# A change to a kernel

A Trainium2 kernel in raw Bass. Each change is traced through the code before it is run; then its result is given, and at the end why.

## The inputs

From the reference program:

~~~python
kernel_name = 'mk_conv_attn_hybrid_d2_conv_nchw256_r2_3d7b80'
~~~

The reference program's inputs, by name, type and shape:

~~~text
x: float32 [4, 128, 32, 32]
L0_conv_gn_scale: float32 [128]
L0_conv_gn_bias: float32 [128]
L0_conv_Wq: float32 [128, 128]
L0_conv_bq: float32 [128]
L0_conv_Wk: float32 [128, 128]
L0_conv_bk: float32 [128]
L0_conv_Wv: float32 [128, 128]
L0_conv_bv: float32 [128]
L0_conv_Wp: float32 [128, 128]
L0_conv_bp: float32 [128]
L1_attn_W_qkv: float32 [128, 384]
L1_attn_W_out: float32 [128, 128]
L1_attn_b_out: float32 [128]
L1_ffn_router_w: float32 [8, 128]
L1_ffn_w1: float32 [8, 128, 128]
L1_ffn_b1: float32 [8, 128]
L1_ffn_w2: float32 [8, 128, 128]
L1_ffn_b2: float32 [8, 128]
~~~

## The kernel

This version passes the check below. Parts that the changes do not touch are left out, as marked.

~~~python
from contextlib import ExitStack
import concourse.bass as bass
from concourse import mybir
FP32 = mybir.dt.float32
FP32R = mybir.dt.float32r
ALU = mybir.AluOpType
ACT = mybir.ActivationFunctionType
AX = mybir.AxisListType
B, C, T = 4, 128, 1024
GROUP = C // 32
HEADS, HEAD = 4, 32
E = 8
P = 128
BANK = 512
TILES = T // P
QUAD = BANK // P
HALVES = T // BANK
SCALE = float(C) ** -0.5
GN_EPS, LN_EPS = 1e-6, 1e-5
SETUP_UNITS = ["gn_mean", "gn_var", "wvT", "wpv", "bias_o"]
ATTENTION = dict(
    qk=["q0", "q1", "k0", "k1"], v=["v0", "v1"], xT=["xT0", "xT1"],
    T=[[f"T{i}a", f"T{i}b"] for i in range(TILES)],
)
LINEAR = dict(u=["u0", "u1"], kT=["kT0", "kT1"], p=["p0", "p1"])
ROUTING = dict(o=["o0", "o1"], w=["w0", "w1"], lg=["lg0", "lg1"], z=["z0", "z1"], c=["c0", "c1"])
def attention_units(linear, routing):
    T, L, R = ATTENTION["T"], linear, routing
    return (
        T[6] * L + ["ctx"] * R + ["q0"] + T[7] * L + ["m2"] * R + ["q1", "k0"] + ["m3"] * R + ["k1"]
        + ["PV1"] * L + ROUTING["o"] * R + ["OT1"] * L + ATTENTION["v"]
        + ["gn_mean", "l1qT", "routerT", "b1T", "gn_var"] * (not L) + T[0]
        + T[1] + ATTENTION["xT"]
        + ROUTING["w"] * R + T[2]
# ... lines 35 to 49 stand in the diff
        self.banks, self.before = banks, before
    def bank(self, unit):
        return self.banks[unit][0]
    def earlier(self, unit):
        bank, n = self.banks[unit]
        return self.before[bank] + n
def place_of(units, before, first=0, wide=None):
    count, found, turn = list(before), {}, first
    for n, unit in enumerate(units):
        if wide is not None and n >= wide:
            turn %= 2
        shared = unit == "OT1" and wide is None
        bank = found["PV1"][0] if shared else turn % 4
        found[unit] = (bank, count[bank] - before[bank])
        count[bank] += 1
        turn += not shared
    return Place(found, before), count, turn
ORDER = {}
def conv_attention_moe(nc, x, gn_scale, gn_bias, wq, bq, wk, bk, wv, bv, wp, bp,
                       w_qkv, w_out, b_out, router, w1, b1, w2, b2, out):
    ORDER.clear()
    SETUP, before, turn = place_of(SETUP_UNITS, [0] * 4)
    FIRST, before, turn = place_of(attention_units(0, 0), before, turn)
    SECOND, before, turn = place_of(attention_units(1, 0), before, turn)
    LOOP, after_one, after_turn = place_of(attention_units(1, 1), before, turn)
    assert after_turn % 4 == turn % 4
    loops = [n - k for n, k in zip(after_one, before)]
    def loop_place(b):
        return Place(LOOP.banks, [n + (b - 2) * k for n, k in zip(before, loops)])
    TAIL, tail_end, turn = place_of(TAIL_UNITS, [n + (B - 2) * k for n, k in zip(before, loops)],
                                    turn, TAIL_UNITS.index("OT1"))
    END, _, _ = place_of(END_UNITS, tail_end, turn, 0)
    def y_place(m):
        return Place({"y0": (2, 0), "y1": (3, 0)}, [tail_end[k] + m for k in range(4)])
    scratch_z = nc.dram_tensor("scratch_z", (B * HALVES, C, BANK), FP32).ap()
# ... lines 85 to 87 left out
    ctx = ExitStack()
    with ctx:
        def sb(name, shape, dt=FP32):
            return ctx.enter_context(nc.sbuf_tensor(name, shape, dt))
        def sem(name):
            return ctx.enter_context(nc.semaphore(name))
# ... lines 94 to 113 left out
        h_f = sb("h_f", [C, T])
        h_hi, h_lo = sb("h_hi", [C, T], FP32R), sb("h_lo", [C, T], FP32R)
# ... lines 116 to 144 left out
        lg = sb("lg", [P, TILES, E])
# ... lines 146 to 156 left out
        hs_hi = [m[:, n * BANK:(n + 1) * BANK] for m in (h_hi, q_hi) for n in range(2)]
        hs_lo = [m[:, n * BANK:(n + 1) * BANK] for m in (h_lo, q_lo) for n in range(2)]
        x_of = [xb, gel, hs, out_s]
        zT_early, cT_early = out_s[:, :], z_in[0:2 * E, :]
        zT_late, cT_late = xb[:, :], h_f[0:2 * E, :]
        scores = ctx.enter_context(nc.psum_tensor("scores", [P, 4, BANK], FP32))
        ring = ctx.enter_context(nc.psum_tensor("ring", [P, 4, BANK], FP32))
# ... lines 164 to 181 left out
        h_hi_made, h_lo_made = sem("h_hi_made"), sem("h_lo_made")
# ... lines 183 to 189 left out
        u_hi_made, m3_hi_made, w_hi_made = sem("u_hi_made"), sem("m3_hi_made"), sem("w_hi_made")
# ... lines 191 to 204 left out
        block = ctx.enter_context(nc.Block())
# ... lines 206 to 230 left out
        def half(m, n):
            return m[:, n * BANK:(n + 1) * BANK]
        @block.sync
        def _(sp):
            passed[sp] = passed_sp
            sp.dma_start(half(xb, 0), x_v[0, :, 0:BANK]).then_inc(ld_x[0], 16)
# ... lines 237 to 271 left out
            def load_routed(m, h):
# ... lines 273 to 276 left out
                sp.dma_start(half(z_in, h), scratch_z[m * HALVES + h]).then_inc(z_loaded[h], 16)
# ... lines 278 to 291 left out
            def result(m, h, more):
                wait_drained(sp, y_place(m), f"y{h}")
                apart(sp)
                sp.dma_start(out_v[m, :, h * BANK:(h + 1) * BANK], half(out_s, h)).then_inc(stored[h], 16)
# ... lines 296 to 314 left out
        def _(pool):
# ... lines 316 to 344 left out
            def norm_x(b):
                affine_of(b)
                pool.tensor_scalar(h_f[:, :], xb[:, :], affine[:, 0:1], affine[:, 1:2], ALU.mult, ALU.add)
                pool.tensor_scalar(h_hi[:, :], xb[:, :], affine[:, 0:1], affine[:, 1:2],
# ... lines 349 to 351 left out
                for n in range(HALVES):
                    pool.tensor_tensor(half(h_lo, n), half(h_f, n), half(h_hi, n).bitcast(FP32), ALU.subtract
                                       ).then_inc(h_lo_made, 1)
# ... lines 355 to 385 left out
            for n in range(HALVES):
                pool.tensor_scalar(half(h_f, n), half(xb, n), gmul[:, 0:1], gadd[:, 0:1],
# ... lines 388 to 406 left out
            for n, (name, raw, hi, lo) in enumerate((("w1", w1_raw, w1_hi, w1_lo),
# ... lines 408 to 411 left out
                pool.tensor_tensor(lo[:, :], raw, hi[:, :].bitcast(FP32), ALU.subtract
# ... lines 413 to 437 left out
        def _(act):
            act.dma_start(half(xb, 1), x_v[0, :, BANK:T]).then_inc(ld_x0b, 16)
# ... lines 440 to 442 left out
            def split_first():
                for n in range(HALVES):
                    act.wait_ge(h_half, n + 1)
                    act.activation(half(h_hi, n), half(h_f, n), ACT.Copy).then_inc(h_hi_made, 1)
            def project(place, unit, hi, bias):
                wait_filled(act, place, unit)
                act.activation(half(hi, int(unit[1])), ps(place, unit), ACT.Identity, bias=bias
                               ).then_inc(qk_hi_made, 1)
            def project_v(place):
                for n in range(HALVES):
                    wait_filled(act, place, f"v{n}")
                    act.activation(half(v_hi, n), ps(place, f"v{n}"), ACT.Copy).then_inc(v_hi_made, 1)
# ... lines 455 to 462 left out
            def take_o(place, g):
                wait_filled(act, place, f"PV{g}")
                act.activation(o_s[:, :], ps(place, f"PV{g}"), ACT.Copy).then_inc(drained[place.bank(f"PV{g}")], 1)
# ... lines 466 to 471 left out
            def turn_normed(place, kind, hi, made):
                for n in range(HALVES):
                    wait_filled(act, place, f"{kind}{n}")
                    act.activation(hi[n], ps(place, f"{kind}{n}"), ACT.Copy).then_inc(made, 1)
            def key_softmax(place, lb):
                act.wait_ge(k_max, lb + 1)
                for n in range(HALVES):
                    act.activation(half(p1, n), ps(place, f"kT{n}"), ACT.Exp, bias=kst[:, 2:3],
                                   accum_out=kst[:, 4 + n:5 + n]).then_inc(drained[place.bank(f"kT{n}")], 1)
            def turn_keys(place):
                for n in range(HALVES):
                    unit = f"p{n}"
                    wait_filled(act, place, unit)
                    act.activation(p1T[:, n * QUAD:(n + 1) * QUAD, :], as_tiles(ps(place, unit)), ACT.Copy
                                   ).then_inc(drained[place.bank(unit)], 1)
            def take_m3(place):
                wait_filled(act, place, "m3")
                act.activation(m3_hi[:, :], tile(ps(place, "m3"), 0), ACT.Copy).then_inc(m3_hi_made, 1)
            def take_logits(place):
                for n in range(HALVES):
                    unit = f"lg{n}"
                    wait_filled(act, place, unit)
                    act.activation(half(lgT, n), ps(place, unit)[0:E, :], ACT.Copy
                                   ).then_inc(drained[place.bank(unit)], 1)
            def route_exp(place, lb):
                wait_drained(act, place, "lT")
                act.activation(rt[:, 1, :, :], rt[:, 0, :, :], ACT.Exp).then_inc(r_exp, 1)
            def turn_z(place, lc, zT):
                act.wait_ge(z_stored, lc * 16 + 16)
                for n in range(HALVES):
                    unit = f"z{n}"
                    wait_filled(act, place, unit)
                    act.activation(half(zT, n), ps(place, unit), ACT.Copy).then_inc(drained[place.bank(unit)], 1)
            def w_halves(lb):
                return [wT_hi[:, bass.ds(lb * T + n * BANK, BANK)] for n in range(HALVES)]
            uT_halves = [half(uT_hi, n) for n in range(HALVES)]
            def batch(place, b, la, lc):
                if la is not None:
                    turn_probs(place, 6)
                else:
                    split_first()
                project(place, "q0", q_hi, bqs_c)
                if la is not None:
                    turn_probs(place, 7)
                project(place, "q1", q_hi, bqs_c)
                project(place, "k0", k_hi, bk_c)
# ... lines 518 to 526 stand in the diff
                    softmax(b, 1)
                turn_probs(place, 0)
                turn_probs(place, 1)
                softmax(b, 2)
                if la is not None:
                    wait_drained(act, place, "OT1")
                turn_x(place)
                act.sem_inc(xb_read, 1)
                if la is None:
                    for i in range(2, QUAD):
                        turn_probs(place, i)
                        softmax(b, i + 1)
                else:
                    if lc is not None:
                        turn_normed(place, "w", w_halves(lc), w_hi_made)
                    softmax(b, 3)
                    turn_probs(place, 2)
                    if lc is not None:
                        take_logits(place)
                    turn_probs(place, 3)
                    softmax(b, 4)
                    turn_normed(place, "u", uT_halves, u_hi_made)
                if lc is not None:
                    turn_z(place, lc, zT_early)
                softmax(b, 5)
                if lc is not None:
                    route_exp(place, lc)
                if la is not None:
                    key_softmax(place, la)
                take_o(place, 0)
                turn_probs(place, 4)
                if la is not None:
                    turn_keys(place)
                softmax(b, 6)
                turn_probs(place, 5)
# ... lines 562 to 566 left out
            def gelu(m, s):
# ... lines 568 to 570 left out
                act.activation(half(gel, s % 2), scores[:, s % 2, :], ACT.Gelu, bias=b1_c[:, s % E:s % E + 1]
                               ).then_inc(e_gelu, 1)
            def high(m, s):
# ... lines 574 to 576 left out
                act.activation(hs_hi[s % 4], half(hs, s % 2), ACT.Copy).then_inc(e_hi, 1)
# ... lines 578 to 588 left out
            linear_and_routing = gathered(
                (TAIL_AT["m3"], lambda: take_m3(TAIL)),
                (TAIL_AT["PV"] + 3, lambda: take_o(TAIL, 1)),
                (TAIL_AT["w"], lambda: turn_normed(TAIL, "w", w_halves(lc), w_hi_made)),
                (TAIL_AT["lg"], lambda: take_logits(TAIL)),
                (TAIL_AT["u"], lambda: turn_normed(TAIL, "u", uT_halves, u_hi_made)),
                (TAIL_AT["z"], lambda: turn_z(TAIL, lc, zT_late)),
                (TAIL_AT["kT"] + 1, lambda: route_exp(TAIL, lc)),
                (TAIL_AT["kT"] + 1, lambda: key_softmax(TAIL, la)),
                (TAIL_AT["p"], lambda: turn_keys(TAIL)),
                (END_AT["m3"], lambda: take_m3(END)),
                (END_AT["w"], lambda: turn_normed(END, "w", w_halves(la), w_hi_made)),
                (END_AT["lg"], lambda: take_logits(END)),
                (END_AT["z"], lambda: turn_z(END, la, zT_late)),
                (END_AT["z"] + 1, lambda: route_exp(END, la)),
# ... lines 604 to 610 left out
        def _(dve):
# ... lines 612 to 616 left out
                dve.wait_ge(dve_chain, made[0])
            linked = {}
            def link(chain, lb, ins):
                n, per_batch = linked.get(chain, 0) + 1, dict(linear=LINEAR_CHAIN, routing=ROUTING_CHAIN)[chain]
                linked[chain] = n % per_batch
                signal = dict(linear=linear_chain, routing=routing_chain)[chain]
                ins.then_inc(signal, 1)
                dve.wait_ge(signal, lb * per_batch + n)
            def group_stats(b):
                for n in range(HALVES):
                    dve.wait_ge(ld_x0b if (b, n) == (0, 1) else ld_x[b], 16)
                    last = dve.bn_stats(gst[:, b, n, :], half(x_of[b], n))
                after(last)
            def channel_means(b0, nb):
                for b in range(b0, b0 + nb):
                    last = dve.bn_aggr(gmv[:, b, :], gst[:, b, :, :])
                last.then_inc(gn_mv, 1)
            def group_deviation(place, b0, nb):
                mean, dev = gsum[:, 0, b0:b0 + nb], gsum[:, 1, b0:b0 + nb]
                wait_filled(dve, place, "gn_mean")
                dve.tensor_copy(mean, ps(place, "gn_mean")[:, 0:nb]).then_inc(drained[place.bank("gn_mean")], 1)
                wait_drained(dve, place, "gn_mean")
                after(dve.tensor_tensor(dev, gmv[:, b0:b0 + nb, 0], mean, ALU.subtract))
                after(dve.tensor_tensor(dev, dev, dev, ALU.mult))
                dve.tensor_tensor(dev, dev, gmv[:, b0:b0 + nb, 1], ALU.add).then_inc(gn_mv, 1)
            def group_variance(place, b0, nb):
                wait_filled(dve, place, "gn_var")
                dve.tensor_copy(gsum[:, 2, b0:b0 + nb], ps(place, "gn_var")[:, 0:nb]
                                ).then_inc(drained[place.bank("gn_var")], 1)
            def group_affine(n, b0, nb):
                dve.wait_ge(gn_rstd, n)
                after(dve.tensor_scalar(gmul[:, b0:b0 + nb], gsum[:, 3, b0:b0 + nb], gs_c, None, ALU.mult))
                after(dve.tensor_tensor(gadd[:, b0:b0 + nb], gsum[:, 0, b0:b0 + nb], gmul[:, b0:b0 + nb], ALU.mult))
                dve.tensor_scalar(gadd[:, b0:b0 + nb], gadd[:, b0:b0 + nb], -1.0, gb_c, ALU.mult, ALU.add
                                  ).then_inc(gn_made, 1)
# ... lines 652 to 657 stand in the diff
            channel_means(0, 1)
            dve.wait_ge(ld_w["wq"], 16)
            after(dve.tensor_scalar(wq_sc, wq_raw, SCALE, None, ALU.mult))
            split(wq_sc, wq_hi[:, :], wq_lo[:, :])
            group_deviation(SETUP, 0, 1)
            group_variance(SETUP, 0, 1)
            dve.wait_ge(ld_w["wk"], 16)
            split(wk_raw, wk_hi[:, :], wk_lo[:, :])
            dve.wait_ge(ld_w["gn"], 32)
            group_affine(1, 0, 1)
            dve.wait_ge(ld_w["cols"], 64)
# ... lines 669 to 674 stand in the diff
                              ).then_inc(drained[SETUP.bank("wpv")], 1)
            wait_filled(dve, SETUP, "bias_o")
            dve.tensor_tensor(bias_o, ps(SETUP, "bias_o")[:, 0:1], bp_c, ALU.add
                              ).then_inc(drained[SETUP.bank("bias_o")], 1)
            def setup_rest():
                wait_filled(dve, FIRST, "l1qT")
                dve.tensor_copy(l1qT[:, :], tile(ps(FIRST, "l1qT"), 0)).then_inc(drained[FIRST.bank("l1qT")], 1)
                wait_filled(dve, FIRST, "routerT")
                after(dve.tensor_copy(rt_hi[:, 0:E], ps(FIRST, "routerT")[:, 0:E]))
                dve.tensor_tensor(rt_lo[:, 0:E], ps(FIRST, "routerT")[:, 0:E], rt_hi[:, 0:E].bitcast(FP32),
                                  ALU.subtract).then_inc(drained[FIRST.bank("routerT")], 1)
                wait_filled(dve, FIRST, "b1T")
# ... lines 687 to 697 stand in the diff
                                  ).then_inc(drained[place.bank(unit)], 1)
            def project(place, b, unit, hi, lo, bias):
                n = int(unit[1])
                dve.wait_ge(qk_hi_made, b * 4 + ATTENTION["qk"].index(unit) + 1)
                dve.scalar_tensor_tensor(out=half(lo, n), in0=ps(place, unit), scalar=bias,
                                         in1=half(hi, n).bitcast(FP32), op0=ALU.add, op1=ALU.subtract
                                         ).then_inc(drained[place.bank(unit)], 1)
            def project_v(place, b):
                for n in range(HALVES):
                    low(place, f"v{n}", half(v_hi, n), half(v_lo, n), v_hi_made, b * HALVES + n + 1)
            def row_maximum(b, i):
                dve.wait_ge(s_made, b * TILES + i + 1)
                dve.tensor_reduce(row_max[:, i:i + 1], scores[:, 2 * (i % 2):2 * (i % 2) + 2, :].rearrange("p a t -> p (a t)"),
                                  AX.X, ALU.max, negate=True).then_inc(s_max, 1)
            def turn_probs(place, b, i):
                for n, unit in enumerate((f"T{i}a", f"T{i}b")):
                    dve.wait_ge(p_hi_made, b * (2 * TILES) + 2 * i + n + 1)
                    dve.tensor_tensor(tile_group(pT_lo, n, i), as_tiles(ps(place, unit)),
                                      tile_group(pT_hi, n, i).bitcast(FP32), ALU.subtract
                                      ).then_inc(drained[place.bank(unit)], 1)
            def residual(place, b, g):
                dve.wait_ge(s_exp, b * TILES + (g + 1) * QUAD)
                dve.reciprocal(row_sum[:, 1, g * QUAD:(g + 1) * QUAD], row_sum[:, 0, g * QUAD:(g + 1) * QUAD]
                               ).then_inc(r_made, 1)
                dve.wait_ge(r_made, b * 2 + g + 1)
                if g == 0:
                    wait_drained(dve, place, "xT0")
                    wait_drained(dve, place, "xT1")
                wait_filled(dve, place, f"OT{g}")
                for j in range(QUAD):
                    i = g * QUAD + j
                    last = dve.scalar_tensor_tensor(out=t1[:, i, :], in0=tile(ps(place, f"OT{g}"), j),
                                                    scalar=row_sum[:, 1, i:i + 1], in1=xT[:, i, :],
                                                    op0=ALU.mult, op1=ALU.add)
                last.then_inc(drained[place.bank(f"OT{g}")], 1)
# ... lines 733 to 740 left out
            def norm1_stats(place, lb):
                wait_drained(dve, place, "OT1")
                norm_stats(0, lb, t1)
            def turn_normed(place, kind, hi, lo, made, lb):
                for n in range(HALVES):
                    low(place, f"{kind}{n}", hi[n], lo[n], made, lb * HALVES + n + 1)
            def key_maximum(place, lb):
                for n in range(HALVES):
                    wait_filled(dve, place, f"kT{n}")
                    last = dve.tensor_reduce(kst[:, n:n + 1], ps(place, f"kT{n}"), AX.X, ALU.max, negate=True)
# ... lines 751 to 760 left out
            def take_g(place):
                take(place, "g", gT_s[:, :])
                wait_drained(dve, place, "g")
                dve.sem_inc(g_made, 1)
            def take_ctx(place):
                wait_filled(dve, place, "ctx")
                dve.scalar_tensor_tensor(out=ctx_s[:, :], in0=tile(ps(place, "ctx"), 0), scalar=kst[:, 7:8],
                                         in1=head_mask[:, :], op0=ALU.mult, op1=ALU.mult
                                         ).then_inc(drained[place.bank("ctx")], 1)
            def take_m3(place, lb):
                low(place, "m3", m3_hi[:, :], m3_lo[:, :], m3_hi_made, lb + 1)
# ... lines 772 to 782 left out
            def turn_comb(place, lc, cT):
                dve.wait_ge(c_stored, lc * 16 + 16)
                for n in range(HALVES):
                    unit = f"c{n}"
                    wait_filled(dve, place, unit)
                    dve.tensor_copy(half(cT, n), ps(place, unit)[0:2 * E, :]).then_inc(drained[place.bank(unit)], 1)
# ... lines 789 to 791 left out
            def route(place, lc):
# ... lines 793 to 795 left out
                def less_top():
                    wait_filled(dve, place, "lT")
                    logits = ps(place, "lT")[:, 0:TILES * E].rearrange("p (j e) -> p j e", e=E)
                    link("routing", lc, red(top, logits, AX.X, ALU.max, negate=True))
                    tt(less, logits, over(top), ALU.add).then_inc(drained[place.bank("lT")], 1)
                def part_a():
                    wait_drained(dve, place, "lT")
                    link("routing", lc, dve.tensor_scalar(one, less, 0.0, None, ALU.is_equal))
                    link("routing", lc, tt(one, one, falling_b, ALU.mult))
                    link("routing", lc, red(k1, one, AX.X, ALU.max))
                    link("routing", lc, tt(one, one, over(k1), ALU.is_equal))
                    link("routing", lc, stt(out=left, in0=one, scalar=-3e38, in1=less, op0=ALU.mult, op1=ALU.add))
                def part_b():
                    link("routing", lc, red(second, left, AX.X, ALU.max))
                    link("routing", lc, tt(two, left, over(second), ALU.is_equal))
                    link("routing", lc, tt(two, two, falling_b, ALU.mult))
                    link("routing", lc, red(k2, two, AX.X, ALU.max))
                    link("routing", lc, tt(two, two, over(k2), ALU.is_equal))
                    dve.wait_ge(r_exp, lc + 1)
                    red(total, ex, AX.X, ALU.add)
                    link("routing", lc, tt(one, one, two, ALU.add))
                def part_c():
                    link("routing", lc, tt(one, one, ex, ALU.mult))
                    link("routing", lc, red(both, one, AX.X, ALU.add))
                    link("routing", lc, stt(out=both, in0=total, scalar=1e-12, in1=both, op0=ALU.mult, op1=ALU.max))
                    link("routing", lc, dve.reciprocal(both, both))
                    link("routing", lc, tt(one, one, over(both), ALU.mult))
                    dve.tensor_copy(comb[:, :, 0:E].bitcast(FP32R), one).then_inc(share_hi, 1)
                    dve.wait_ge(share_hi, lc + 1)
                    tt(comb[:, :, E:2 * E], one, comb[:, :, 0:E], ALU.subtract).then_inc(c_made, 1)
                return less_top, part_a, part_b, part_c
            def w_halves(w, lb):
                return [w[:, bass.ds(lb * T + n * BANK, BANK)] for n in range(HALVES)]
            uT_halves = [[half(m, n) for n in range(HALVES)] for m in (uT_hi, uT_lo)]
            def batch(place, b, la, lc):
                if lc is not None:
                    route_less, route_a, route_b, route_c = route(place, lc)
                    take_ctx(place)
# ... lines 834 to 840 stand in the diff
                if lc is not None:
                    take(place, "m2", m2T_s[:, :])
                if la is not None:
                    turn_probs(place, la, 7)
                project(place, b, "q1", q_hi, q_lo, bqs_c)
                project(place, b, "k0", k_hi, k_lo, bk_c)
                if lc is not None:
                    take_m3(place, lc)
                project(place, b, "k1", k_hi, k_lo, bk_c)
                if la is None:
                    group_stats(B - 1)
                    channel_means(1, B - 1)
                if lc is not None:
                    take_out(place, lc)
                    norm2_stats(place, lc)
                row_maximum(b, 0)
                if la is None:
                    project_v(place, b)
                    group_deviation(place, 1, B - 1)
                row_maximum(b, 1)
                if la is not None:
                    residual(place, la, 1)
                    project_v(place, b)
                else:
                    setup_rest()
# ... lines 866 to 876 stand in the diff
                turn_probs(place, b, 2)
                row_maximum(b, 4)
                turn_probs(place, b, 3)
                if la is not None:
                    turn_normed(place, "u", uT_halves[0], uT_halves[1], u_hi_made, la)
                if lc is not None:
                    route_less()
                row_maximum(b, 5)
                if lc is not None:
                    route_a()
                if la is not None:
                    key_maximum(place, la)
                if lc is not None:
                    route_b()
                    route_c()
                if la is not None:
                    key_sums(place, la)
                turn_probs(place, b, 4)
                row_maximum(b, 6)
                if lc is not None:
                    turn_comb(place, lc, cT_early)
# ... lines 898 to 909 stand in the diff
                batch(loop_place(b), b, b - 1, b - 2)
            def weigh(m, s):
                dve.wait_ge(e_gelu, m * (2 * E) + s + 1)
                if not (first_batch(m) and s < 2):
                    dve.wait_ge(e_hi, m * (2 * E) + s - 1)
                    dve.wait_ge(e_lo, m * (2 * E) + s - 1)
                dve.tensor_tensor(half(hs, s % 2), half(gel, s % 2), scores[:, 2 + s % 2, :], ALU.mult
                                  ).then_inc(e_mul, 1)
            def lower(m, s):
                dve.wait_ge(e_hi, m * (2 * E) + s + 1)
                if not (first_batch(m) and s < 4):
                    dve.wait_ge(e_y, m * (2 * E) + s - 3)
                dve.tensor_tensor(hs_lo[s % 4], half(hs, s % 2), hs_hi[s % 4].bitcast(FP32),
                                  ALU.subtract).then_inc(e_lo, 1)
            def result(m, h):
                place = y_place(m)
                dve.wait_ge(e_y, m * (2 * E) + (h + 1) * E)
                dve.wait_ge(z_loaded[h], m * 16 + 16)
                if not first_batch(m):
                    dve.wait_ge(stored[h], m * 16)
                dve.tensor_tensor(half(out_s, h), ps(place, f"y{h}"), half(z_in, h), ALU.add
                                  ).then_inc(drained[place.bank(f"y{h}")], 1)
            def experts(m, between):
                for s in range(2 * E):
                    weigh(m, s)
                    if s > 0:
                        lower(m, s - 1)
                    elif not first_batch(m):
                        lower(m - 1, 2 * E - 1)
                    if s == 3 and not first_batch(m):
                        result(m - 1, 1)
                    if s == E + 3:
                        result(m, 0)
                    between_steps(between, m, s)
            la, lc = B - 1, B - 2
            take_ctx(TAIL)
            turn_probs(TAIL, la, 6)
            take(TAIL, "m2", m2T_s[:, :])
            turn_probs(TAIL, la, 7)
            routes, last_routes = route(TAIL, lc), route(END, la)
            linear_and_routing = gathered(
                (TAIL_AT["m3"], lambda: take_m3(TAIL, lc)),
                (TAIL_AT["o"], lambda: take_out(TAIL, lc)),
                (TAIL_AT["o"], lambda: norm2_stats(TAIL, lc)),
# ... lines 954 to 962 stand in the diff
                (TAIL_AT["kT"] + 3, routes[3]),
                (TAIL_AT["g"], lambda: take_g(TAIL)),
                (TAIL_AT["c"], lambda: turn_comb(TAIL, lc, cT_late)),
                (END_AT["ctx"], lambda: take_ctx(END)),
                (END_AT["m2"], lambda: take(END, "m2", m2T_s[:, :])),
                (END_AT["m3"], lambda: take_m3(END, la)),
                (END_AT["o"], lambda: take_out(END, la)),
                (END_AT["o"], lambda: norm2_stats(END, la)),
                (END_AT["w"], lambda: turn_normed(END, "w", w_halves(wT_hi, la), w_halves(wT_lo, la), w_hi_made, la)),
                (END_AT["lT"], last_routes[0]),
                (END_AT["lT"], last_routes[1]),
                (END_AT["lT"] + 2, last_routes[2]),
                (END_AT["lT"] + 3, last_routes[3]),
                (END_AT["c"], lambda: turn_comb(END, la, cT_late)),
            )
            experts(0, linear_and_routing)
            experts(1, linear_and_routing)
            with dve.Fori(2, B) as m:
                experts(m, {})
            lower(B - 1, 2 * E - 1)
            result(B - 1, 1)
        @block.tensor
        def _(pe):
            passed[pe] = passed_pe
            def open_unit(place, unit):
                if not (isinstance(place.earlier(unit), int) and place.earlier(unit) == 0):
                    pe.wait_ge(drained[place.bank(unit)], place.earlier(unit))
                ORDER.setdefault(place, []).append(unit)
                return ps(place, unit)
            def fill(place, unit, ins):
                ins.then_inc(filled[place.bank(unit)], 1)
            def product3(dst, left, right, start=True, stop=True):
                (lh, ll), (rh, rl) = left, right
                pe.matmul(dst, lh, rh, start=start, stop=False)
                pe.matmul(dst, lh, rl, start=False, stop=False)
# ... lines 998 to 1025 left out
            def project(place, b, unit, hi, lo):
                n = int(unit[1])
                pe.wait_ge(h_lo_made, b * HALVES + n + 1)
                whole(place, unit, (hi[:, :], lo[:, :]), (half(h_hi, n), half(h_lo, n)))
            def project_v(place):
                for n in range(HALVES):
                    dst = open_unit(place, f"v{n}")
                    for j in range(QUAD):
                        i = n * QUAD + j
                        last = product3(tile(dst, j), (tile(h_hi, i), tile(h_lo, i)), (wpv_hi[:, :], wpv_lo[:, :]))
                    fill(place, f"v{n}", last)
            def score(b, i):
                if not (isinstance(b, int) and b == 0 and i < 2):
                    pe.wait_ge(s_exp, b * TILES + i - 1)
                for n in range(HALVES):
                    last = product3(scores[:, 2 * (i % 2) + n, :], (tile(q_hi, i), tile(q_lo, i)),
                                    (half(k_hi, n), half(k_lo, n)))
# ... lines 1043 to 1047 left out
            def attend(place, g, k0, k1):
                unit = f"PV{g}"
# ... lines 1050 to 1061 left out
            def turn_o(place, g):
                wait_drained(pe, place, f"PV{g}")
                turn(place, f"OT{g}", [tile(o_s, j) for j in range(QUAD)])
# ... lines 1065 to 1074 left out
            def keys(place):
                for n in range(HALVES):
                    wait_drained(pe, place, f"u{n}")
                    whole(place, f"kT{n}", (l1k_hi[:, :], l1k_lo[:, :]), (half(uT_hi, n), half(uT_lo, n)))
            def turn_keys(place):
                for n in range(HALVES):
                    wait_drained(pe, place, f"kT{n}")
                    turn(place, f"p{n}", [tile(p1, n * QUAD + j) for j in range(QUAD)])
            def gather_keys(place):
                wait_drained(pe, place, "p0")
                wait_drained(pe, place, "p1")
                dst = open_unit(place, "g")
                for j in range(TILES):
                    last = pe.matmul(dst[:, 0:C], u[:, j, :], p1T[:, j, :], start=j == 0, stop=j == TILES - 1)
                fill(place, "g", last)
            def context(place, lb):
                pe.wait_ge(g_made, lb + 1)
                small(place, "ctx", C, gT_s[:, :], wqkv_s[:, 2 * C:3 * C])
            def merge2(place):
                wait_drained(pe, place, "ctx")
                small(place, "m2", C, ctx_s[:, :], l1qT[:, :])
            def merge3(place):
                wait_drained(pe, place, "m2")
                small(place, "m3", C, m2T_s[:, :], wout_s[:, :])
            def linear_out(place):
                wait_drained(pe, place, "m3")
# ... lines 1101 to 1112 left out
            def logits(place, lb):
                for n in range(HALVES):
                    wait_drained(pe, place, f"w{n}")
                    whole(place, f"lg{n}", (rt_hi[:, :], rt_lo[:, :]), w_of(lb, n))
            def turn_logits(place):
                wait_drained(pe, place, "lg0")
                wait_drained(pe, place, "lg1")
                dst = open_unit(place, "lT")
# ... lines 1121 to 1123 left out
                fill(place, "lT", last)
# ... lines 1125 to 1132 left out
            def batch(place, b, la, lc):
# ... lines 1134 to 1162 left out
                    project_v(place)
                if la is None:
                    pe.wait_ge(ld_w["qkv"], 16)
                    turn(place, "l1qT", [wqkv_s[:, 0:C]])
                    pe.wait_ge(ld_w["rows8"], 32)
                    turn(place, "routerT", [rows8[:, 0, :]], rows=E)
                    turn(place, "b1T", [rows8[:, 1, :]], rows=E)
                    group_variances(place, 2, 1, B - 1)
                turn_probs(place, b, 0)
                score(b, 2)
                turn_probs(place, b, 1)
                turn_x(place, b)
                score(b, 3)
                if lc is not None:
                    turn_w(place, lc)
                turn_probs(place, b, 2)
                score(b, 4)
                if lc is not None:
                    logits(place, lc)
                turn_probs(place, b, 3)
                if la is not None:
                    turn_u(place, la)
                score(b, 5)
                if lc is not None:
                    turn_logits(place)
                if lc is not None:
                    turn_z(place, lc)
                if la is not None:
                    keys(place)
                attend(place, 0, 0, TILES)
                turn_probs(place, b, 4)
                score(b, 6)
                if la is not None:
                    turn_keys(place)
                if lc is not None:
# ... lines 1198 to 1206 stand in the diff
                batch(loop_place(b), b, b - 1, b - 2)
            def hidden(m, s):
                h, e = s // E, s % E
                if first_batch(m) and s < 2:
                    pe.wait_ge(s_exp, B * TILES)
                else:
                    pe.wait_ge(e_gelu, m * (2 * E) + s - 1)
                    pe.wait_ge(e_mul, m * (2 * E) + s - 1)
                product3(scores[:, s % 2, :], (tile(w1_hi, e), tile(w1_lo, e)), w_of(m, h))
                pe.wait_ge(c_loaded[h], m * 16 + 16)
                pe.matmul(scores[:, 2 + s % 2, :], pick[:, e, :], cb_in[:, h, :], start=True, stop=True
                          ).then_inc(e_h, 1)
            def outward(m, s):
                h, e = s // E, s % E
                place = y_place(m)
                dst = ps(place, f"y{h}")
                if e == 0:
                    open_unit(place, f"y{h}")
                    pe.matmul(dst, b2_hi[:, :], cb_in[:, h, :], start=True, stop=False)
                    pe.matmul(dst, b2_lo[:, :], cb_in[:, h, :], start=False, stop=False)
                pe.wait_ge(e_lo, m * (2 * E) + s + 1)
                last = product3(dst, (tile(w2_hi, e), tile(w2_lo, e)), (hs_hi[s % 4], hs_lo[s % 4]),
                                start=False, stop=e == E - 1)
                last.then_inc(e_y, 1)
            def experts(m, between):
                for s in range(2 * E):
                    hidden(m, s)
                    if s >= 3:
                        outward(m, s - 3)
                    elif not first_batch(m):
                        outward(m - 1, 2 * E + s - 3)
                    between_steps(between, m, s)
            la, lc = B - 1, B - 2
            turn_probs(TAIL, la, 6)
            context(TAIL, lc)
# ... lines 1242 to 1245 left out
            linear_and_routing = gathered(
                (TAIL_AT["m3"], lambda: merge3(TAIL)),
                *((TAIL_AT["PV"] + n, lambda n=n: attend(TAIL, 1, 2 * n, 2 * n + 2)) for n in range(4)),
                (TAIL_AT["o"], lambda: linear_out(TAIL)),
                (TAIL_AT["OT"], lambda: turn_o(TAIL, 1)),
                (TAIL_AT["w"], lambda: turn_w(TAIL, lc)),
                (TAIL_AT["lg"], lambda: logits(TAIL, lc)),
                (TAIL_AT["u"], lambda: turn_u(TAIL, la)),
                (TAIL_AT["lT"], lambda: turn_logits(TAIL)),
                (TAIL_AT["z"], lambda: turn_z(TAIL, lc)),
                (TAIL_AT["kT"], lambda: keys(TAIL)),
                (TAIL_AT["p"], lambda: turn_keys(TAIL)),
                (TAIL_AT["g"], lambda: gather_keys(TAIL)),
                (TAIL_AT["c"], lambda: turn_comb(TAIL, lc)),
                (END_AT["ctx"], lambda: context(END, la)),
                (END_AT["m2"], lambda: merge2(END)),
                (END_AT["m3"], lambda: merge3(END)),
                (END_AT["o"], lambda: linear_out(END)),
                (END_AT["w"], lambda: turn_w(END, la)),
                (END_AT["lg"], lambda: logits(END, la)),
                (END_AT["lT"], lambda: turn_logits(END)),
                (END_AT["z"], lambda: turn_z(END, la)),
                (END_AT["c"], lambda: turn_comb(END, la)),
# ... lines 1269 to 1296 left out
~~~

## The check

Each version is built for the chip and then run in the instruction-level simulator with its race detector on. The run must end, and the outputs must be finite and agree with the reference within bounds. A version can fail by a data race, a semaphore race, a deadlock, NaN or inf, wrong values, a read of memory that it has not written, or a refusal by the build. The simulator fills memory that was never written with NaN and refuses most reads of bytes that still belong to an earlier tile.

## Change 1, to the kernel above

~~~diff
--- before.py
+++ after.py
@@ -35,15 +35,15 @@
         + ROUTING["lg"] * R + T[3] + LINEAR["u"] * L
         + ["lT"] * R + ROUTING["z"] * R + LINEAR["kT"] * L + ["PV0"] + T[4]
         + LINEAR["p"] * L + ROUTING["c"] * R + T[5]
-        + ["OT0"] + ["g"] * L
+        + ["g"] * L + ["OT0"]
     )
 TAIL_UNITS = (ATTENTION["T"][6] + ["ctx"] + ATTENTION["T"][7] + ["m2", "m3", "PV1"] + ROUTING["o"]
               + ["OT1"] + ROUTING["w"] + ROUTING["lg"] + LINEAR["u"] + ["lT"] + ROUTING["z"]
               + LINEAR["kT"] + LINEAR["p"] + ["g"] + ROUTING["c"])
 END_UNITS = (["ctx", "m2", "m3"] + ROUTING["o"] + ROUTING["w"] + ROUTING["lg"] + ["lT"]
              + ROUTING["z"] + ROUTING["c"])
-TAIL_AT = dict(m3=0, o=1, PV=1, OT=6, w=7, lg=9, u=9, lT=10, z=10, kT=11, p=14, g=15, c=16)
-END_AT = dict(ctx=16, m2=17, m3=18, o=19, w=23, lg=24, lT=25, z=25, c=30)
+TAIL_AT = dict(m3=0, o=1, PV=1, OT=6, w=7, lg=9, u=10, lT=10, z=10, kT=12, p=15, g=16, c=17)
+END_AT = dict(ctx=17, m2=18, m3=19, o=20, w=24, lg=25, lT=26, z=26, c=31)
 LINEAR_CHAIN, ROUTING_CHAIN = 5, 17
 class Place:
     def __init__(self, banks, before):
@@ -518,9 +518,10 @@
                 if lc is not None:
                     take_m3(place)
                 project(place, "k1", k_hi, bk_c)
+                if la is not None:
+                    take_o(place, 1)
                 softmax(b, 0)
                 if la is not None:
-                    take_o(place, 1)
                     softmax(b, 1)
                 project_v(place)
                 if la is None:
@@ -652,6 +653,11 @@
             def split(raw, hi, lo):
                 after(dve.tensor_copy(hi, raw))
                 dve.tensor_tensor(lo, raw, hi.bitcast(FP32), ALU.subtract).then_inc(setup_made, 1)
+            def low_first():
+                for n in range(HALVES):
+                    dve.wait_ge(h_hi_made, n + 1)
+                    dve.tensor_tensor(half(h_lo, n), half(h_f, n), half(h_hi, n).bitcast(FP32), ALU.subtract
+                                      ).then_inc(h_lo_made, 1)
             dve.memset(rt_hi[:, :].bitcast(FP32), 0.0)
             dve.memset(rt_lo[:, :].bitcast(FP32), 0.0)
             group_stats(0)
@@ -669,6 +675,7 @@
             dve.tensor_scalar(bqs_c, bq_c, SCALE, None, ALU.mult).then_inc(setup_made, 1)
             wait_filled(dve, SETUP, "wvT")
             dve.tensor_copy(wvT[:, :], tile(ps(SETUP, "wvT"), 0)).then_inc(drained[SETUP.bank("wvT")], 1)
+            low_first()
             wait_filled(dve, SETUP, "wpv")
             after(dve.tensor_copy(wpv_hi[:, :], tile(ps(SETUP, "wpv"), 0)))
             dve.tensor_tensor(wpv_lo[:, :], tile(ps(SETUP, "wpv"), 0), wpv_hi[:, :].bitcast(FP32), ALU.subtract
@@ -687,11 +694,6 @@
                 dve.tensor_copy(b1_c[:, :], ps(FIRST, "b1T")[:, 0:E]).then_inc(drained[FIRST.bank("b1T")], 1)
                 dve.wait_ge(ld_w["qkv"], 16)
                 split(wqkv_s[:, C:2 * C], l1k_hi[:, :], l1k_lo[:, :])
-            def low_first():
-                for n in range(HALVES):
-                    dve.wait_ge(h_hi_made, n + 1)
-                    dve.tensor_tensor(half(h_lo, n), half(h_f, n), half(h_hi, n).bitcast(FP32), ALU.subtract
-                                      ).then_inc(h_lo_made, 1)
             def low(place, unit, hi, lo, made, count):
                 dve.wait_ge(made, count)
                 dve.tensor_tensor(lo, ps(place, unit)[:, 0:lo.shape[-1]], hi.bitcast(FP32), ALU.subtract
@@ -834,7 +836,6 @@
                 if la is not None:
                     turn_probs(place, la, 6)
                 else:
-                    low_first()
                     for n in range(1, B - 1):
                         group_stats(n)
                 project(place, b, "q0", q_hi, q_lo, bqs_c)
@@ -866,11 +867,11 @@
                     group_variance(place, 1, B - 1)
                 turn_probs(place, b, 0)
                 row_maximum(b, 2)
-                if la is not None:
-                    norm1_stats(place, la)
                 if la is None:
                     group_affine(2, 1, B - 1)
                 turn_probs(place, b, 1)
+                if la is not None:
+                    norm1_stats(place, la)
                 row_maximum(b, 3)
                 if lc is not None:
                     turn_normed(place, "w", w_halves(wT_hi, lc), w_halves(wT_lo, lc), w_hi_made, lc)
@@ -898,12 +899,12 @@
                 turn_probs(place, b, 5)
                 row_maximum(b, 7)
                 if la is not None:
+                    take_g(place)
+                if la is not None:
                     dve.wait_ge(t1b_made, la + 1)
                 else:
                     dve.wait_ge(experts_split, 3)
                 residual(place, b, 0)
-                if la is not None:
-                    take_g(place)
             batch(FIRST, 0, None, None)
             batch(SECOND, 1, 0, None)
             with dve.Fori(2, B) as b:
@@ -954,9 +955,9 @@
                 (TAIL_AT["OT"], lambda: residual(TAIL, la, 1)),
                 (TAIL_AT["OT"], lambda: norm1_stats(TAIL, la)),
                 (TAIL_AT["w"], lambda: turn_normed(TAIL, "w", w_halves(wT_hi, lc), w_halves(wT_lo, lc), w_hi_made, lc)),
+                (TAIL_AT["u"], lambda: turn_normed(TAIL, "u", uT_halves[0], uT_halves[1], u_hi_made, la)),
                 (TAIL_AT["lT"], routes[0]),
                 (TAIL_AT["lT"], routes[1]),
-                (TAIL_AT["u"], lambda: turn_normed(TAIL, "u", uT_halves[0], uT_halves[1], u_hi_made, la)),
                 (TAIL_AT["kT"], lambda: key_maximum(TAIL, la)),
                 (TAIL_AT["kT"] + 2, routes[2]),
                 (TAIL_AT["kT"] + 2, lambda: key_sums(TAIL, la)),
@@ -1198,9 +1199,9 @@
                     turn_comb(place, lc)
                 turn_probs(place, b, 5)
                 score(b, 7)
+                if la is not None:
+                    gather_keys(place)
                 turn_o(place, 0)
-                if la is not None:
-                    gather_keys(place)
             batch(FIRST, 0, None, None)
             batch(SECOND, 1, 0, None)
             with pe.Fori(2, B) as b:
~~~

### Trace

1. The hunks, in order.
- `attention_units`: `g` now precedes `OT0`, which swaps their ring banks.
- `TAIL_AT`/`END_AT`: `u` goes 9→10, `kT` 11→12, `p`, `g`, `c` and every END step one later.
- Scalar batch: `take_o(place, 1)` goes before `softmax(b, 0)` (o_s, `PV1`).
- Vector setup: `low_first` is defined earlier and called between the `wvT` and `wpv` evacuations (h_lo, `h_lo_made`); its old definition and call go.
- Vector batch: `norm1_stats` goes after `turn_probs(place, b, 1)`; `take_g` before the `t1b_made` wait and `residual(place, b, 0)`.
- Vector tail: `u` is listed before `routes[0]`.
- PE batch: `gather_keys` before `turn_o(place, 0)`.

2. Banks for the swap. Setup takes 5 turns and FIRST 27, so SECOND starts at turn 32, bank 0. There p0=0, p1=1, T5a=2, T5b=3, then g=0 and OT0=1. `PV1` and `OT1` share bank 0. The next turn is bank 2.

3. LOOP from bank 2: T6 2,3; ctx 0; q0 1; T7 2,3; m2 0; q1 1; k0 2; m3 3; k1 0; PV1 1; o 2,3; OT1 1; v 0,1; through p 2,3; c 0,1; T5 2,3; g 0; OT0 1. The total is unchanged and `after_turn % 4 == turn % 4` holds. Earlier occupants c0 and c1 are drained by `turn_comb(place, lc, cT_early)` before `take_g`. PE, unit list and Vector agree: g, then OT0.

4. Could the swap deadlock? `gather_keys` waits for p0 and p1, which Scalar drains in `turn_keys` before `softmax(b, 6)`; it needs nothing from `residual(0)`. Next batch, ctx in bank 0 follows g and q0 in bank 1 follows OT0; both drains precede the next Vector batch. gT_s is rewritten after `take_ctx` waited for the former ctx fill, so its reader is done.

5. Scalar `take_o(1)`. Does filling `PV1` need `softmax(b, 0)`? `score(b, 0)` and `score(b, 1)` wait for `s_exp` at 8b-1 and 8b, both met by the previous batch. `score(b, 2)`, which needs 8b+1, is printed after `project_v`, while `PV1` precedes v in the units. PV1's bank was held in LOOP by q1, drained earlier. PE's exact batch opening is left out, yet no ordering allowed by the unit list requires the softmax. For o_s, the old reader `turn_o(0)` precedes `PV1` on PE, whose matmuls, the Trainium skill states, complete in program order.

6. `low_first` in setup. It waits `h_hi_made` 1 then 2, from `split_first`, which waits `h_half`. Pool's `half(h_f, n)` uses gmul and gadd, made by `group_affine(1, 0, 1)` above the new call. Does anything there need wpv or bias_o drained? `split_first` waits only for `h_half`; earlier Scalar and Pool setup is partly left out, and no printed line there waits on these. PE's bias_o reuses bank 0, whose gn_mean drain precedes. `h_lo_made` still reaches 1 and 2, and q0 needs 1. SBUF operands are the former ones.

7. `norm1_stats`, now after `turn_probs(1)`. That wait is met by Scalar's `turn_probs(place, 1)`, which precedes `softmax(b, 2)`. The printed Scalar batch has no normalisation step before it. Consumers, `turn_u` and `turn_normed "u"`, come later, after T3. The linear chain's internal order stays.

8. Tail banks: OT1 0; w 1,0; lg 1,0; u 1,0; lT 1; z 0,1; kT 0,1; p 0,1; g 0; c 1,0; END continues at 1. At step 10 PE fills u, then lT must await u0's drain, then z1 awaits lT. Vector at step 10 drains u before `routes[0]`; Scalar makes `u_hi_made` at step 10 before `turn_z`. Had lT stayed listed first on Vector, a cycle would arise; the moved line prevents it.

9. Later steps: kT 12, exp and softmax 13, `routes[2]` 14, `routes[3]` and p 15, g 16, c 17 then ctx 17. END lT and z 26, exp 27, routes 28 and 29, c 31. Two experts rounds give steps 0 to 31, so 31 is still visited. Relative to `result(0,0)` at 11, `result(0,1)` at 19 and `result(1,0)` at 27, z and c stay on their former sides. DMA order on sync is partly left out, but these boundaries do not cross.

10. No fault emerges. The riskiest change is the shared step 10, closed by the moved `(TAIL_AT["u"], ...)` entry ahead of `routes[0]`; next is `low_first`, closed by `group_affine(1, 0, 1)` preceding it. The forecast is a pass, with the unseen setup waits as the residual doubt.

Verdict before the run: it passes the check (chance of passing: 87 in 100).

### Result

The version passed the check.

## Why change 1 passed

A near version deadlocked:

~~~text
DeadlockException: Deadlock detected!
simulate(): machine quiescent with 15 timeline(s) still parked — deadlock:
  Core 0: PE waits for ACT, ACT waits for PE.
  The program has branches, so an instruction said to be still to come may never run.
  Core 0: PE is stuck at I-3809 (EventSemaphore, just before kernel.py:1124): drained1 (Sem105) is 47 and must be >= 48. ACT I-872 (Activation, kernel.py:504) would add 1, 
~~~

From that version to this one:

~~~diff
--- before.py
+++ after.py
@@ -956,7 +956,7 @@
                 (TAIL_AT["OT"], lambda: norm1_stats(TAIL, la)),
                 (TAIL_AT["w"], lambda: turn_normed(TAIL, "w", w_halves(wT_hi, lc), w_halves(wT_lo, lc), w_hi_made, lc)),
+                (TAIL_AT["u"], lambda: turn_normed(TAIL, "u", uT_halves[0], uT_halves[1], u_hi_made, la)),
                 (TAIL_AT["lT"], routes[0]),
                 (TAIL_AT["lT"], routes[1]),
-                (TAIL_AT["u"], lambda: turn_normed(TAIL, "u", uT_halves[0], uT_halves[1], u_hi_made, la)),
                 (TAIL_AT["kT"], lambda: key_maximum(TAIL, la)),
                 (TAIL_AT["kT"] + 2, routes[2]),
~~~

The most fragile place is tail step 10. `TAIL_AT` now has `u=10` beside `lT=10`, so only list order separates them.

Tail ring banks run `lg0` 1, `lg1` 0, `u0` 1, `u1` 0, `lT` 1. On PE, `turn_u` comes first. `turn_logits` then opens `lT` through `open_unit`, which waits on `drained` for bank 1, including the drain of `u0`. Vector alone gives that drain, through `turn_normed(TAIL, "u", ...)`. `routes[0]` is `less_top`, which begins with `wait_filled(dve, place, "lT")`. The `u` entry listed ahead of `routes[0]` keeps the order sound.

The near version listed `u` after both routes: Vector waits for `lT`, PE waits for `u0`'s drain. The message shows PE at `drained1` 47 of 48. By `place_of`, bank 1 has 43 units before the tail (1 in setup, 7 in FIRST, 9 in SECOND and 13 in each of two LOOP rounds), then `T7a`, `PV1`, `w0` and `lg0`, so the 48th drain is that of `u0`. It names Scalar I-872, by count the activation in `turn_z`, as a possible adder. That would be `z1`, bank 1, itself behind `lT`. The message's PE–Scalar pair is therefore a consequence; Vector's part is read from the code. The old kernel was protected by `u=9`.

The rule comes from the code: a wait must not precede, on its own queue, the increment its producer needs.

The trace in hindsight. The forecast was right. Step 8 decided it: it found that `lT` awaits `u0`'s drain, predicted the cycle with the old Vector order, and named the moved entry that prevents it. The near run shows that deadlock.

The recount agrees: 27 units in FIRST, turn 32 before SECOND, LOOP from bank 2, and steps up to 31.

Steps 5, 6, 7 and 9 rest partly on left-out lines: PE's batch opening, Pool's and Scalar's setup, the normalisation helpers and the sync queue. The pass settles the residual doubt over setup waits for the simulator. The chip was not run.

To carry over. When a schedule table moves one unit into the same step as another sharing its bank, compare each engine's list order at that step: the drain that frees the bank must be queued before any wait for the bank's next fill.
